# A change to a kernel

A Trainium2 kernel in Tile for eight cores. Each change is traced through the code before it is run; then its result is given, and at the end why.

## The inputs

From the reference program:

~~~python
kernel_name = 'mk_adj_resnorm_d1_adj_r2_4fe635'
_drawn_inputs = setup_float32
def setup_float32(seed: int=0):
    np.random.seed(seed)
    _w = jnp.asarray
    def _rec_inputs():
        import jax
        import jax.numpy as jnp
        _gk = jax.random.key(0)
        x = 7.22e-05 + 1 * jax.random.normal(jax.random.fold_in(_gk, 1), (32, 256, 256), jnp.float32)
        _a = jax.random.bernoulli(jax.random.fold_in(_gk, 2), 0.0625, (32, 256, 256))
        _a = jnp.logical_or(_a, jnp.swapaxes(_a, -1, -2))
        _a = jnp.logical_or(_a, jnp.eye(256, dtype=bool))
        _af = _a.astype(jnp.float32)
        _af = _af * jax.random.uniform(jax.random.fold_in(_gk, 3), (32, 256, 256), jnp.float32, 0.05, 1)
        adj = _af
        return (x, adj)
    x, adj = _rec_inputs()
    def _L0_gnn_setup():
        import jax, jax.numpy as jnp
        import numpy as np
        EMBED_DIM = 256
        NUM_HEADS = 8
        HEAD_DIM = EMBED_DIM // NUM_HEADS
        SCALE = HEAD_DIM ** (-0.5)
        B, S = (16, 512)
        key = jax.random.key(0)
        ks = jax.random.split(key, 12)
        init = lambda k, shape: jax.random.normal(k, shape, dtype=jnp.float32) * EMBED_DIM ** (-0.5)
        return {'x': jax.random.normal(ks[0], (B, S, EMBED_DIM), dtype=jnp.float32), 'adj_matrix': jax.random.uniform(ks[1], (B, S, S), dtype=jnp.float32), 'bond_matrix': jax.random.uniform(ks[2], (B, S, S), dtype=jnp.float32), 'Wq': init(ks[3], (EMBED_DIM, EMBED_DIM)), 'bq': jnp.zeros((EMBED_DIM,), jnp.float32), 'Wk': init(ks[4], (EMBED_DIM, EMBED_DIM)), 'bk': jnp.zeros((EMBED_DIM,), jnp.float32), 'Wv': init(ks[5], (EMBED_DIM, EMBED_DIM)), 'bv': jnp.zeros((EMBED_DIM,), jnp.float32), 'Wo': init(ks[6], (EMBED_DIM, EMBED_DIM)), 'bo': jnp.zeros((EMBED_DIM,), jnp.float32), 'seq_len': S}
    _L0_gnn_all = _L0_gnn_setup()
    _L0_gnn_in = {k: v for k, v in _L0_gnn_all.items() if k in ('Wq', 'bq', 'Wk', 'bk', 'Wv', 'bv', 'Wo', 'bo')}
    del _L0_gnn_all
    return {'x': x, 'adj': adj, 'L0_gnn_Wq': _L0_gnn_in['Wq'], 'L0_gnn_bq': _L0_gnn_in['bq'], 'L0_gnn_Wk': _L0_gnn_in['Wk'], 'L0_gnn_bk': _L0_gnn_in['bk'], 'L0_gnn_Wv': _L0_gnn_in['Wv'], 'L0_gnn_bv': _L0_gnn_in['bv'], 'L0_gnn_Wo': _L0_gnn_in['Wo'], 'L0_gnn_bo': _L0_gnn_in['bo']}
def setup_float32(seed=0):
    import zlib
    import numpy as np
    out = dict(_drawn_inputs(seed))
    spreads = {'L0_gnn_bq': (0.0, 0.457),
     'L0_gnn_bk': (0.0, 0.57),
     'L0_gnn_bv': (0.0, 0.1),
     'L0_gnn_bo': (0.0, 0.1)}
    factors = {}
    for name, (base, spread) in spreads.items():
        noise = np.random.default_rng([zlib.crc32(name.encode()), seed]).standard_normal(out[name].shape)
        drawn = base * np.exp(spread * noise) if base else spread * noise
        out[name] = jnp.asarray(drawn.astype(out[name].dtype))
    for name, factor in factors.items():
        out[name] = (out[name] * factor).astype(out[name].dtype)
    return out
def setup_inputs():
    return {k: jnp.asarray(v).astype(jnp.bfloat16) for k, v in setup_float32(0).items()}
~~~

## The kernel

This version passes the check below.

~~~python
from concourse import mybir
from concourse.masks import make_identity
from concourse.replica_groups import (
    CoreAddress,
    get_dma_mask_from_physical,
    logical_to_physical_core_id,
)
BF16 = mybir.dt.bfloat16
F32 = mybir.dt.float32
AF = mybir.ActivationFunctionType
ALU = mybir.AluOpType
AX = mybir.AxisListType
POOL = mybir.EngineType.Pool
SP = mybir.EngineType.SP
B, S, E, H, D = 4, 256, 256, 8, 32
EPS = 1e-5
SCALE2 = 2.0 * D ** -0.5
CORES = ("core_a", "core_b", "hbm")
def input_shard_spec():
    return {"x": (CORES, None, None), "adj": (CORES, None, None)}
def route_to_rank0(arm):
    rank = arm.logical % 8
    me = logical_to_physical_core_id(arm.logical, 0)
    dst = logical_to_physical_core_id(arm.logical - rank, 0)
    to = CoreAddress.from_physical(dst)
    return rank, to.pnc, to.rid, get_dma_mask_from_physical(me, dst)
def arrivals_at_rank0(arm):
    dst = logical_to_physical_core_id(arm.logical, 0)
    return sum(
        get_dma_mask_from_physical(logical_to_physical_core_id(arm.logical + r, 0), dst).bit_count()
        for r in range(1, 8)
    )
def kernel(tc, ins, outs):
    nc = tc.nc
    x, adj, out = ins["x"], ins["adj"], outs[0]
    L = B - 1
    with (
        tc.sbuf_pool(name="const", bufs=1) as const,
        tc.sbuf_pool(name="work", bufs=2) as work,
        tc.psum_pool(name="ps_s", bufs=2) as ps_s,
        tc.psum_pool(name="ps_m", bufs=3) as ps_m,
        tc.psum_pool(name="ps_c", bufs=1) as ps_c,
    ):
        xa = const.tile([128, B, 2, 2, E], BF16, name="xa")
        wn = {k: const.tile([128, 2, E], BF16, name=f"wn_{k}") for k in "qkvo"}
        wT = {k: const.tile([128, 2, E], BF16, name=f"wT_{k}") for k in "qkvo"}
        bias = const.tile([128, 4, 2], BF16, name="bias")
        bo2 = const.tile([128, E], BF16, name="bo2")
        ones = const.tile([128, 128], BF16, name="ones")
        half = const.tile([128, 2], F32, name="half")
        eps = const.tile([128, 1], F32, name="eps")
        ident = const.tile([128, 128], BF16, name="ident")
        cent = const.tile([128, 2, E], BF16, name="cent")
        warm = const.tile([128, 256], BF16, name="warm")
        xaT = [const.tile([128, 2, 2, S], BF16, name=f"xaT{b}") for b in range(B)]
        qT = [[const.tile([128, S], BF16, name=f"qT{b}{g}") for g in range(2)] for b in range(B)]
        kT = [[const.tile([128, S], BF16, name=f"kT{b}{g}") for g in range(2)] for b in range(B)]
        va = [const.tile([128, 2, H, D + 1], BF16, name=f"va{b}") for b in range(B)]
        rall = const.tile([128, B, 2, H], F32, name="rall")
        y = [const.tile([128, 2, E], BF16, name=f"y{b}") for b in range(L)]
        ylast = [const.tile([128, E], BF16, name=f"ylast{j}") for j in range(2)]
        land = const.tile([128, L, 7, 2, E], BF16, name="land")
        landlast = const.tile([128, 2, 7, E], BF16, name="landlast")
        def load(i, src, b0, b1):
            nc.sync.dma_start(
                out=xa[:, b0:b1, i], in_=src[b0:b1].rearrange("b (j p) e -> p b j e", p=128)
            )
        def load_w(k):
            nc.sync.dma_start(
                out=wn[k][:], in_=ins[f"L0_gnn_W{k}"][:, :].rearrange("(g p) e -> p g e", p=128)
            )
        nc.scalar.preload_act_table_set("natural_log_exp_and_others")
        nc.vector.memset(warm[:], 0.0)
        load(0, x, 0, 1)
        load_w("q")
        load_w("k")
        load(1, adj, 0, 1)
        load_w("v")
        load(0, x, 1, 2)
        load(1, adj, 1, 2)
        load_w("o")
        load(0, x, 2, 3)
        load(0, x, 3, 4)
        load(1, adj, 2, 3)
        load(1, adj, 3, 4)
        def load_bias(i):
            src = ins[f"L0_gnn_b{'qkvo'[i]}"]
            nc.gpsimd.dma_start(out=bias[:, i], in_=src[:].rearrange("(g p) -> p g", p=128))
        make_identity(nc, ident[:])
        load_bias(0)
        load_bias(1)
        load_bias(2)
        load_bias(3)
        nc.vector.memset(ones[:], 1.0)
        nc.vector.memset(bo2[:], 0.0)
        nc.gpsimd.memset(half[:], -0.5)
        nc.gpsimd.memset(eps[:], EPS)
        for b in range(B):
            nc.gpsimd.memset(va[b][:, :, :, D : D + 1], 1.0)
        nc.gpsimd.memset(cent[:], -1.0 / E)
        for g in range(2):
            nc.gpsimd.tensor_scalar(
                cent[:, g, g * 128 : (g + 1) * 128], ident[:], -1.0 / E, None, op0=ALU.add
            )
        def act_copy(o, i):
            nc.scalar.activation(o, i, AF.Copy)
        def dve_copy(o, i):
            nc.vector.tensor_copy(o, i)
        def transposes(p, src):
            for ec in range(2):
                for j in range(2):
                    nc.tensor.transpose(
                        p[:, ec, j * 128 : (j + 1) * 128], src[:, j, ec * 128 : (ec + 1) * 128], ident[:]
                    )
        def transpose4(dst, src, copy):
            p = ps_m.tile([128, 2, 256], BF16, name="pt4", tag="m")
            transposes(p, src)
            copy(dst, p[:])
        def transpose_xa(b, copy):
            p = ps_m.tile([128, 2, 2, 256], BF16, name="pt8", tag="m")
            for i in range(2):
                transposes(p[:, i], xa[:, b, i])
            copy(xaT[b][:], p[:])
        def proj_qk(which, b, gs, eng):
            i = "qk".index(which)
            dst = (qT, kT)[i][b]
            p = ps_m.tile([128, len(gs), S], F32, name="pq", tag="m")
            for n, g in enumerate(gs):
                for ec in range(2):
                    nc.tensor.matmul(
                        p[:, n], wT[which][:, ec, g * 128 : (g + 1) * 128], xaT[b][:, 0, ec],
                        start=ec == 0, stop=ec == 1,
                    )
            for n, g in enumerate(gs):
                bp = bias[:, i, g : g + 1]
                if eng == "act":
                    nc.scalar.activation(dst[g][:], p[:, n], AF.Identity, bias=bp)
                else:
                    nc.vector.tensor_scalar(dst[g][:], p[:, n], bp, None, op0=ALU.add)
        def proj_v(b, copy):
            p = ps_m.tile([128, 2, H, D], F32, name="pv", tag="m")
            for kc in range(2):
                for ec in range(2):
                    nc.tensor.matmul(
                        p[:, kc], xaT[b][:, 0, ec, kc * 128 : (kc + 1) * 128], wT["v"][:, ec],
                        start=ec == 0, stop=ec == 1,
                    )
            copy(va[b][:, :, :, 0:D], p[:])
        def prep_out(copy):
            p = ps_m.tile([128, 2, E], F32, name="pw", tag="m")
            for fc in range(2):
                for g in range(2):
                    nc.tensor.matmul(
                        p[:, fc], wn["o"][:, g, fc * 128 : (fc + 1) * 128], cent[:, g], start=g == 0, stop=g == 1
                    )
            copy(wT["o"][:], p[:])
        def prep_bias():
            p = ps_m.tile([1, E], F32, name="pb", tag="m")
            for g in range(2):
                nc.tensor.matmul(p[:], bias[:, 2, g : g + 1], wT["o"][:, g], start=g == 0, stop=False)
            for g in range(2):
                nc.tensor.matmul(p[:], bias[:, 3, g : g + 1], cent[:, g], start=False, stop=g == 1)
            dve_copy(bo2[0:1, :], p[:])
        def unit_mm(b, u):
            if b < L:
                s = ps_s.tile([128, 2, 2, S], F32, name="s", tag="s")
                for kc in range(2):
                    for hh in range(2):
                        g, r = divmod(2 * u + hh, 4)
                        rw = slice(32 * r, 32 * r + 32)
                        nc.tensor.matmul(
                            s[:, hh, kc], kT[b][g][rw, kc * 128 : (kc + 1) * 128], qT[b][g][rw, :],
                            start=True, stop=True,
                        )
            else:
                j, a = divmod(u, 2)
                s = ps_s.tile([128, 2, 2, 2, 128], F32, name="s2", tag="s")
                for g in range(2):
                    for kc in range(2):
                        for rr in range(2):
                            r = 2 * a + rr
                            rw = slice(32 * r, 32 * r + 32)
                            nc.tensor.matmul(
                                s[:, rr, g, kc], kT[b][g][rw, kc * 128 : (kc + 1) * 128],
                                qT[b][g][rw, j * 128 : (j + 1) * 128], start=True, stop=True,
                            )
            return s
        def unit_mult(b, u, s):
            if b < L:
                m = work.tile([128, 2, 2, S], BF16, name="m", tag="sm", bufs=3)
                nc.vector.tensor_tensor(
                    m[:], s[:], xaT[b][:, 1].unsqueeze(1).to_broadcast([128, 2, 2, S]), op=ALU.mult
                )
                return m
            j, a = divmod(u, 2)
            m = work.tile([128, 4, 2, 128], BF16, name="m2", tag="sm", bufs=3)
            n = 2 if u == 3 else 4
            for i in range(0, 4, n):
                nc.vector.tensor_tensor(
                    m[:, i : i + n], s[:].rearrange("p r g k q -> p (r g) k q")[:, i : i + n],
                    xaT[b][:, 1, :, j * 128 : (j + 1) * 128].unsqueeze(1).to_broadcast([128, n, 2, 128]),
                    op=ALU.mult,
                )
            return m
        def unit_exp(b, u, m, pT):
            if b < L:
                nc.scalar.activation(pT[:, 2 * u : 2 * u + 2], m[:], AF.Exp, scale=SCALE2)
                return
            j, a = divmod(u, 2)
            n = 2 if u == 3 else 4
            for i in range(0, 4, n):
                nc.scalar.activation(
                    pT[:, j, 4 * a + i : 4 * a + i + n], m[:, i : i + n], AF.Exp, scale=SCALE2
                )
        def pv_mm(b, j, pT, c, rows):
            for r in rows:
                for g in range(2):
                    h = 4 * g + r
                    for kc in range(2):
                        lhs = pT[:, h, kc, j * 128 : (j + 1) * 128] if b < L else pT[:, j, 2 * r + g, kc]
                        nc.tensor.matmul(c[:, h], lhs, va[b][:, kc, h], start=kc == 0, stop=kc == 1)
        def pv_norm(b, j, c, cn):
            r = rall[:, b, j].unsqueeze(2)
            nc.vector.reciprocal(r, c[:, :, D : D + 1])
            nc.vector.tensor_tensor(
                cn.rearrange("p (h d) -> p h d", d=D), c[:, :, 0:D], r.to_broadcast([128, H, D]), op=ALU.mult
            )
        def pv(b, j, pT, cn):
            c = ps_c.tile([128, H, D + 1], F32, name="c", tag="c")
            pv_mm(b, j, pT, c, range(4))
            pv_norm(b, j, c, cn)
        def ctx_T(js, cns, copy):
            n = 128 * len(js)
            pt = ps_m.tile([128, 2, n], BF16, name="pt", tag="m")
            for i in range(len(js)):
                for g in range(2):
                    nc.tensor.transpose(
                        pt[:, g, i * 128 : (i + 1) * 128], cns[i][:, g * 128 : (g + 1) * 128], ident[:]
                    )
            cT = work.tile([128, 2, n], BF16, name="cT", tag="cT")
            copy(cT[:], pt[:])
            return cT
        def out_res(b, js):
            o = ps_m.tile([128, len(js), E], F32, name="o", tag="m")
            for i, j in enumerate(js):
                for ec in range(2):
                    nc.tensor.matmul(
                        o[:, i], xaT[b][:, 0, ec, j * 128 : (j + 1) * 128], cent[:, ec],
                        start=i + ec == 0, stop=False,
                    )
                nc.tensor.matmul(o[:, i], ones[:], bo2[:], start=False, stop=False)
            return o
        def out_ctx(o, cT):
            for i in range(o.shape[1]):
                for g in range(2):
                    nc.tensor.matmul(
                        o[:, i], cT[:, g, i * 128 : (i + 1) * 128], wT["o"][:, g],
                        start=False, stop=g == 1 and i == o.shape[1] - 1,
                    )
        def norm_pool(b, o):
            oc = work.tile([128, 2, E], F32, name="oc", tag="oc")
            act_copy(oc[:], o[:])
            sq = work.tile([128, 2, E], F32, name="sq", tag="sq")
            ss = work.tile([128, 2], F32, name="ss", tag="ss")
            nc.gpsimd.tensor_tensor(sq[:], oc[:], oc[:], op=ALU.mult)
            w = E // 2
            while w:
                dst = sq[:, :, 0:w] if w > 1 else ss[:].unsqueeze(2)
                nc.gpsimd.tensor_tensor(dst, sq[:, :, 0:w], sq[:, :, w : 2 * w], op=ALU.add)
                w //= 2
            nc.gpsimd.tensor_scalar(ss[:], ss[:], 1.0 / E, EPS, op0=ALU.mult, op1=ALU.add)
            nc.gpsimd.tensor_tensor(ss[:], ss[:], half[:], op=ALU.pow)
            nc.gpsimd.tensor_tensor(
                y[b][:], oc[:], ss[:].unsqueeze(2).to_broadcast([128, 2, E]), op=ALU.mult
            )
        def stats_act(b, o):
            sq = work.tile([128, E], F32, name="sqa", tag="sqa")
            ss = work.tile([128, 2], F32, name="ssa", tag="ssa")
            for j in range(2):
                nc.scalar.activation(sq[:], o[:, j], AF.Square, accum_out=ss[:, j : j + 1])
            nc.gpsimd.tensor_scalar(ss[:], ss[:], 1.0 / E, EPS, op0=ALU.mult, op1=ALU.add)
            nc.gpsimd.tensor_tensor(ss[:], ss[:], half[:], op=ALU.pow)
            return ss
        def scale_act(b, o, ss):
            for j in range(2):
                nc.scalar.activation(y[b][:, j], o[:, j], AF.Copy, scale=ss[:, j : j + 1])
        def norm_dve(o, dst):
            st = work.tile([128, 6], F32, name="st", tag="st")
            mv = work.tile([128, 2], F32, name="mv", tag="mv")
            nc.vector.bn_stats(st[:], o)
            nc.vector.bn_aggr(mv[:], st[:])
            nc.scalar.activation(mv[:, 1:2], mv[:, 1:2], AF.Ln, bias=eps[:])
            nc.scalar.activation(mv[:, 1:2], mv[:, 1:2], AF.Exp, scale=-0.5)
            nc.vector.tensor_scalar(dst, o, mv[:, 0:1], mv[:, 1:2], op0=ALU.subtract, op1=ALU.mult)
        def norm_act(o, dst):
            sq = work.tile([128, E], F32, name="sql", tag="sqa")
            ss = work.tile([128, 1], F32, name="ssl", tag="ssl")
            nc.scalar.activation(sq[:], o, AF.Square, accum_out=ss[:])
            nc.scalar.activation(ss[:], ss[:], AF.Ln, scale=1.0 / E, bias=eps[:])
            nc.scalar.activation(ss[:], ss[:], AF.Exp, scale=-0.5)
            nc.scalar.activation(dst, o, AF.Copy, scale=ss[:])
        with tc.collective(
            replica_groups=[list(range(8))], shared_outs=[land[:], landlast[:]], sems=B + 1
        ) as cc:
            waited = []
            def ship(sem, src, mine, slot, landing, theirs):
                for arm in tc.SwitchCoreId([POOL, SP], n=128):
                    rank, pnc, rid, mask = route_to_rank0(arm)
                    if rank:
                        cc.remote_dma(
                            slot(rank - 1), src, remote_sem=cc.sems[sem],
                            pid=pnc, routing_id=rid, dma_engine_mask=mask,
                        )
                    else:
                        if not waited:
                            cc.wait_entry_barrier(synchronizes=[land[:], landlast[:]])
                        nc.sync.dma_start(out=mine, in_=src)
                        cc.wait_inc(cc.sems[sem], arrivals_at_rank0(arm), acquire=[landing])
                        for dst, part in theirs:
                            nc.sync.dma_start(out=dst, in_=part)
                waited.append(1)
            out_bj = out.rearrange("(r b) (j p) e -> b j p r e", b=B, p=128)
            def ship_batch(b):
                ship(
                    b, y[b][:], out[b].rearrange("(j p) e -> p j e", p=128),
                    lambda r: land[:, b, r], land[:, b],
                    [(out_bj[b, j][:, 1:8], land[:, b, :, j]) for j in range(2)],
                )
            def ship_last(j):
                ship(
                    L + j, ylast[j][:], out[L, j * 128 : (j + 1) * 128],
                    lambda r: landlast[:, j, r], landlast[:, j],
                    [(out_bj[L, j][:, 1:8], landlast[:, j])],
                )
            pTs, cns, hold = {}, {}, {}
            def attend_pv(p, j):
                if j == 0:
                    cns[p] = work.tile([128, 2, E], BF16, name="cn", tag="cn")
                pv(p, j, pTs[p], cns[p][:, j])
            def attend_T(p, copy):
                hold[p] = ctx_T((0, 1), [cns[p][:, 0], cns[p][:, 1]], copy)
            def attend_out(p):
                o = out_res(p, (0, 1))
                out_ctx(o, hold[p])
                norm_pool(p, o)
                ship_batch(p)
            def last_cn(j):
                cns[L, j] = work.tile([128, E], BF16, name="cnl", tag="cnl")
                return cns[L, j][:]
            def warmup(n):
                wp = ps_m.tile([128, 256], F32, name="wp", tag="m")
                for _ in range(n):
                    nc.tensor.matmul(wp[:], warm[:, 0:128], warm[:], start=True, stop=True)
            def side(b, u):
                if b == 0:
                    if u == 0:
                        proj_qk("q", 0, (1,), "act")
                        proj_qk("k", 0, (1,), "act")
                        transpose4(wT["v"][:], wn["v"], act_copy)
                    if u == 1:
                        transpose_xa(1, dve_copy)
                        proj_v(0, act_copy)
                    if u == 2:
                        proj_qk("q", 1, (0, 1), "act")
                        proj_qk("k", 1, (0, 1), "dve")
                    if u == 3:
                        prep_out(dve_copy)
                        proj_v(1, act_copy)
                    return
                p = b - 1
                if b < L:
                    if u == 0:
                        if p > 0:
                            attend_out(p - 1)
                        transpose_xa(b + 1, dve_copy)
                        if p == 0:
                            prep_bias()
                    if u == 1:
                        proj_qk("q", b + 1, (0, 1), "act")
                        attend_pv(p, 0)
                    if u == 2:
                        proj_qk("k", b + 1, (0, 1), "act")
                        attend_pv(p, 1)
                    if u == 3:
                        attend_T(p, dve_copy)
                        proj_v(b + 1, act_copy)
                else:
                    if u == 0:
                        attend_out(p - 1)
                        attend_pv(p, 0)
                    if u == 1:
                        attend_pv(p, 1)
                        attend_T(p, dve_copy)
                        hold["o"] = out_res(p, (0, 1))
                    if u == 2:
                        out_ctx(hold["o"], hold[p])
                        hold["ss"] = stats_act(p, hold["o"])
                        pv(L, 0, pTs[L], last_cn(0))
                    if u == 3:
                        hold["c"] = ps_c.tile([128, H, D + 1], F32, name="c", tag="c")
                        pv_mm(L, 1, pTs[L], hold["c"], (0, 1))
            with tc.manual_schedule(
                engines={mybir.EngineType.PE, mybir.EngineType.DVE, mybir.EngineType.Activation}
            ):
                warmup(10)
                transpose4(xaT[0][:, 0], xa[:, 0, 0], dve_copy)
                warmup(2)
                transpose4(wT["q"][:], wn["q"], act_copy)
                warmup(1)
                transpose4(wT["k"][:], wn["k"], dve_copy)
                warmup(1)
                transpose4(xaT[0][:, 1], xa[:, 0, 1], dve_copy)
                proj_qk("q", 0, (0,), "act")
                proj_qk("k", 0, (0,), "dve")
                units = [(b, u) for b in range(B) for u in range(4)]
                s_next = unit_mm(0, 0)
                for i, (b, u) in enumerate(units):
                    if u == 0:
                        if b < L:
                            pTs[b] = work.tile([128, H, 2, S], BF16, name="pT", tag="pT")
                        else:
                            pTs[b] = work.tile([128, 2, H, 2, 128], BF16, name="pT2", tag="pT")
                    m = unit_mult(b, u, s_next)
                    if i + 1 < len(units):
                        s_next = unit_mm(*units[i + 1])
                    side(b, u)
                    unit_exp(b, u, m, pTs[b])
                cT = ctx_T((0,), [cns[L, 0][:]], dve_copy)
                o = [out_res(L, (j,)) for j in range(2)]
                out_ctx(o[0], cT)
                norm_dve(o[0][:, 0], ylast[0][:])
                ship_last(0)
                pv_mm(L, 1, pTs[L], hold["c"], (2, 3))
                scale_act(L - 1, hold["o"], hold["ss"])
                ship_batch(L - 1)
                pv_norm(L, 1, hold["c"], last_cn(1))
                cT = ctx_T((1,), [cns[L, 1][:]], dve_copy)
                out_ctx(o[1], cT)
                norm_act(o[1][:, 0], ylast[1][:])
                ship_last(1)
~~~

## The check

Each version is built for the chip and then run in the instruction-level simulator with its race detector on. The run must end, and the outputs must be finite and agree with the reference within bounds. A version can fail by a data race, a semaphore race, a deadlock, NaN or inf, wrong values, a read of memory that it has not written, or a refusal by the build. The simulator fills memory that was never written with NaN and refuses most reads of bytes that still belong to an earlier tile. Tile gives a tile its slot at its first write; tiles of one tag take their slots in the order in which the code first writes them, while other ready work may be reordered; a deadlock over slots is found when the kernel is built.

## Change 1, to the kernel above

~~~diff
--- before.py
+++ after.py
@@ -121,6 +121,11 @@
             for i in range(2):
                 transposes(p[:, i], xa[:, b, i])
             copy(xaT[b][:], p[:])
+        def transpose_w(k, g, copy):
+            p = ps_m.tile([128, 2, 128], BF16, name="ptw", tag="m")
+            for ec in range(2):
+                nc.tensor.transpose(p[:, ec], wn[k][:, g, ec * 128 : (ec + 1) * 128], ident[:])
+            copy(wT[k][:, :, g * 128 : (g + 1) * 128], p[:])
         def proj_qk(which, b, gs, eng):
             i = "qk".index(which)
             dst = (qT, kT)[i][b]
@@ -160,7 +165,7 @@
                 nc.tensor.matmul(p[:], bias[:, 2, g : g + 1], wT["o"][:, g], start=g == 0, stop=False)
             for g in range(2):
                 nc.tensor.matmul(p[:], bias[:, 3, g : g + 1], cent[:, g], start=False, stop=g == 1)
-            dve_copy(bo2[0:1, :], p[:])
+            act_copy(bo2[0:1, :], p[:])
         def unit_mm(b, u):
             if b < L:
                 s = ps_s.tile([128, 2, 2, S], F32, name="s", tag="s")
@@ -225,8 +230,12 @@
             nc.vector.tensor_tensor(
                 cn.rearrange("p (h d) -> p h d", d=D), c[:, :, 0:D], r.to_broadcast([128, H, D]), op=ALU.mult
             )
-        def pv(b, j, pT, cn):
-            c = ps_c.tile([128, H, D + 1], F32, name="c", tag="c")
+        def pv_tile(alt=False):
+            if alt:
+                return ps_m.tile([128, H, D + 1], F32, name="cm", tag="m")
+            return ps_c.tile([128, H, D + 1], F32, name="c", tag="c")
+        def pv(b, j, pT, cn, alt=False):
+            c = pv_tile(alt)
             pv_mm(b, j, pT, c, range(4))
             pv_norm(b, j, c, cn)
         def ctx_T(js, cns, copy):
@@ -241,7 +250,10 @@
             copy(cT[:], pt[:])
             return cT
         def out_res(b, js):
-            o = ps_m.tile([128, len(js), E], F32, name="o", tag="m")
+            if b < L:
+                o = ps_m.tile([128, len(js), E], F32, name="o", tag="m")
+            else:
+                o = ps_s.tile([128, 4, E], F32, name="ol", tag="s")[:, 0 : len(js)]
             for i, j in enumerate(js):
                 for ec in range(2):
                     nc.tensor.matmul(
@@ -281,6 +293,13 @@
             nc.gpsimd.tensor_scalar(ss[:], ss[:], 1.0 / E, EPS, op0=ALU.mult, op1=ALU.add)
             nc.gpsimd.tensor_tensor(ss[:], ss[:], half[:], op=ALU.pow)
             return ss
+        def norm_mixed(b, o):
+            oc = work.tile([128, 2, E], F32, name="oc", tag="oc")
+            ss = stats_act(b, o)
+            act_copy(oc[:], o[:])
+            nc.gpsimd.tensor_tensor(
+                y[b][:], oc[:], ss[:].unsqueeze(2).to_broadcast([128, 2, E]), op=ALU.mult
+            )
         def scale_act(b, o, ss):
             for j in range(2):
                 nc.scalar.activation(y[b][:, j], o[:, j], AF.Copy, scale=ss[:, j : j + 1])
@@ -333,16 +352,15 @@
                     [(out_bj[L, j][:, 1:8], landlast[:, j])],
                 )
             pTs, cns, hold = {}, {}, {}
-            def attend_pv(p, j):
+            def attend_pv(p, j, alt=False):
                 if j == 0:
                     cns[p] = work.tile([128, 2, E], BF16, name="cn", tag="cn")
-                pv(p, j, pTs[p], cns[p][:, j])
+                pv(p, j, pTs[p], cns[p][:, j], alt)
             def attend_T(p, copy):
                 hold[p] = ctx_T((0, 1), [cns[p][:, 0], cns[p][:, 1]], copy)
-            def attend_out(p):
-                o = out_res(p, (0, 1))
-                out_ctx(o, hold[p])
-                norm_pool(p, o)
+            def attend_out(p, norm):
+                out_ctx(hold["o", p], hold[p])
+                norm(p, hold["o", p])
                 ship_batch(p)
             def last_cn(j):
                 cns[L, j] = work.tile([128, E], BF16, name="cnl", tag="cnl")
@@ -352,29 +370,32 @@
                 for _ in range(n):
                     nc.tensor.matmul(wp[:], warm[:, 0:128], warm[:], start=True, stop=True)
             def side(b, u):
-                if b == 0:
-                    if u == 0:
+                p = b - 1
+                if u == 0:
+                    if b == 0:
+                        transpose_w("q", 1, act_copy)
+                        transpose_w("k", 1, act_copy)
                         proj_qk("q", 0, (1,), "act")
                         proj_qk("k", 0, (1,), "act")
-                        transpose4(wT["v"][:], wn["v"], act_copy)
+                        return
+                    if p > 0:
+                        attend_out(p - 1, norm_pool if b < L else norm_mixed)
+                    if b < L:
+                        transpose_xa(b + 1, dve_copy)
+                    proj_v(b, act_copy)
+                    if b == 1:
+                        prep_bias()
+                elif b == 0:
                     if u == 1:
                         transpose_xa(1, dve_copy)
-                        proj_v(0, act_copy)
+                        transpose4(wT["v"][:], wn["v"], act_copy)
                     if u == 2:
                         proj_qk("q", 1, (0, 1), "act")
                         proj_qk("k", 1, (0, 1), "dve")
                     if u == 3:
                         prep_out(dve_copy)
-                        proj_v(1, act_copy)
-                    return
-                p = b - 1
-                if b < L:
-                    if u == 0:
-                        if p > 0:
-                            attend_out(p - 1)
-                        transpose_xa(b + 1, dve_copy)
-                        if p == 0:
-                            prep_bias()
+                        proj_v(0, act_copy)
+                elif b < L:
                     if u == 1:
                         proj_qk("q", b + 1, (0, 1), "act")
                         attend_pv(p, 0)
@@ -383,35 +404,30 @@
                         attend_pv(p, 1)
                     if u == 3:
                         attend_T(p, dve_copy)
-                        proj_v(b + 1, act_copy)
+                        hold["o", p] = out_res(p, (0, 1))
                 else:
-                    if u == 0:
-                        attend_out(p - 1)
+                    if u == 1:
                         attend_pv(p, 0)
-                    if u == 1:
-                        attend_pv(p, 1)
+                        attend_pv(p, 1, alt=True)
+                        hold["o", p] = out_res(p, (0, 1))
+                    if u == 2:
                         attend_T(p, dve_copy)
-                        hold["o"] = out_res(p, (0, 1))
-                    if u == 2:
-                        out_ctx(hold["o"], hold[p])
-                        hold["ss"] = stats_act(p, hold["o"])
+                        out_ctx(hold["o", p], hold[p])
+                        hold["ss"] = stats_act(p, hold["o", p])
                         pv(L, 0, pTs[L], last_cn(0))
                     if u == 3:
-                        hold["c"] = ps_c.tile([128, H, D + 1], F32, name="c", tag="c")
+                        hold["c"] = pv_tile(alt=True)
                         pv_mm(L, 1, pTs[L], hold["c"], (0, 1))
             with tc.manual_schedule(
                 engines={mybir.EngineType.PE, mybir.EngineType.DVE, mybir.EngineType.Activation}
             ):
                 warmup(10)
                 transpose4(xaT[0][:, 0], xa[:, 0, 0], dve_copy)
-                warmup(2)
-                transpose4(wT["q"][:], wn["q"], act_copy)
-                warmup(1)
-                transpose4(wT["k"][:], wn["k"], dve_copy)
-                warmup(1)
-                transpose4(xaT[0][:, 1], xa[:, 0, 1], dve_copy)
+                transpose_w("q", 0, act_copy)
+                transpose_w("k", 0, dve_copy)
                 proj_qk("q", 0, (0,), "act")
                 proj_qk("k", 0, (0,), "dve")
+                transpose4(xaT[0][:, 1], xa[:, 0, 1], dve_copy)
                 units = [(b, u) for b in range(B) for u in range(4)]
                 s_next = unit_mm(0, 0)
                 for i, (b, u) in enumerate(units):
@@ -431,7 +447,7 @@
                 norm_dve(o[0][:, 0], ylast[0][:])
                 ship_last(0)
                 pv_mm(L, 1, pTs[L], hold["c"], (2, 3))
-                scale_act(L - 1, hold["o"], hold["ss"])
+                scale_act(L - 1, hold["o", L - 1], hold["ss"])
                 ship_batch(L - 1)
                 pv_norm(L, 1, hold["c"], last_cn(1))
                 cT = ctx_T((1,), [cns[L, 1][:]], dve_copy)
~~~

### Trace

1. The diff, in order.
 - `transpose_w`: new tile `ptw`, [128,2,128] BF16, tag "m"; writes half of `wT[k]`.
 - `prep_bias`: the copy into `bo2[0:1, :]` moves from DVE to ACT.
 - `pv_tile` / `pv(..., alt)`: the PV accumulator may come from `ps_m` tag "m" instead of `ps_c`.
 - `out_res`: for b == L the tile is `ol`, [128,4,E] F32, tag "s", sliced.
 - `norm_mixed`: Square sums on ACT, copy to `oc`, scaling on GpSimd.
 - `attend_out(p, norm)` takes `hold["o", p]`, made earlier.
 - `side`: reorders `transpose_w`, `transpose4` of v, `proj_v`, `out_res`, `attend_pv`.
 - Prologue: fewer warmups, half transposes of q and k, the `xaT[0][:, 1]` transpose later.
 - Tail: key `hold["o", L - 1]`.

2. `transpose_w` indices. `wn[p, g, e]` holds W[g*128+p, e]. The old path writes `p[:, ec, j*128:...]` from `src[:, j, ec*128:...]`; the new one writes `p[:, ec]` from `wn[k][:, g, ec*128:...]` and copies to `wT[k][:, :, g*128:(g+1)*128]`. With g in the role of j the bytes are the same. Transposes are BF16 into 128-element dense runs, 256 bytes each, so the whole-word pairing of 2-byte transposes in PSUM places each element correctly. Source and destination of the copy are both [128,2,128].

3. Are both halves of `wT` written before they are read? The prologue writes g=0, then `proj_qk("q", 0, (0,), ...)` reads `wT[...][:, ec, 0:128]`. At (0,0), `transpose_w("q", 1, act_copy)` and the k line precede `proj_qk("q", 0, (1,), "act")`. Heads 0 to 3 are g=0, so `unit_mm(0,0)` and `unit_mm(0,1)` need only g=0. `unit_mm(0,2)` is issued at i=1, after `side(0,0)` wrote `qT[0][1]` and `kT[0][1]`. `transpose4(xaT[0][:, 1], ...)` still precedes `unit_mult(0,0)`. Every read has an earlier writer.

4. The moved v path. `wT["v"]` is written at (0,1); `proj_v(0)` reads it at (0,3). `proj_v(b, act_copy)` then runs at (1,0), (2,0) and (3,0), where `xaT[b]` is already present from (b-1,0), or from (0,1) for b=1. The first reads of `va`: `va[0]` at (1,1), `va[1]` at (2,1), `va[2]` at (3,1), `va[3]` at (3,2). Each follows its write. The ones column comes from the unchanged memset.

5. `prep_bias` runs at (1,0), after `prep_out` at (0,3) filled `wT["o"]`. The first reader of `bo2`, `out_res(0, ...)`, now runs at (1,3). ACT may read PSUM and write BF16 to SBUF; the partition start is 0 on both sides. The DVE memset of `bo2` precedes it, and the dependency over the tile orders the two engines.

6. PSUM space. `s` is 2*2*256*4 = 4096 bytes, two banks; `ol` is 4*256*4 = 4096, the same. Two slots of tag "s" take four banks, three of "m" take three, and "c" takes one: eight. `cm` is 8*33*4 = 1056 bytes, so it fits one "m" bank; `ptw` is 512 bytes. Nothing grows.

7. Does tag "m" jam at the long-lived tiles? In batches 1 and 2, `hold["o", p]` is first written at (p+1,3), after `pt` was copied out, and released by ACT reads at (p+2,0). Until the next side call only "s" tiles are written. At (2,0) `attend_out` comes before `transpose_xa` and `proj_v`, so at most one long tile is live and two slots turn over.
 At (3,1): `c` in `ps_c`, then `cm` in "m", released by `pv_norm`, then `hold["o",2]`. At (3,2): `pt`, copied by DVE. At (3,3): `hold["c"]` from "m". Live now: `hold["o",2]` and `hold["c"]`, leaving one slot.
 In the tail, `ctx_T((0,), ...)` uses that slot and its DVE copy frees it. Both `out_res(L, (j,))` use tag "s". `ctx_T((1,), ...)` comes after `scale_act` and `pv_norm`, and could use the third slot anyway. No tile waits on a reader issued later.

8. Would a strict rotation of slots change that? The earlier kernel held `hold["o"]` in "m" while `pt`, `o[0]` and `o[1]`, the third tile after it, were written, with its release only at `scale_act` afterwards. That order passes, so allocation takes a free slot. The new tail needs no more than this.

9. Tag "s" in the tail: `unit_mm(3,3)` is issued at i=14 and no unit is issued at i=15. `ol` for j=0 needs `unit_mult(3,2)` done, and j=1 needs `unit_mult(3,3)`; both precede it in DVE order. `o.shape[1]` is 1 for the slice, so `out_ctx` ends with `stop` at i=0, and `o[0][:, 0]` is [128,E]. The only written part, `[:, 0:1]`, is the only part read.

10. Accumulation flags. `out_res` starts with `start=i + ec == 0`, which clears the bank; the j=1 region then overwrites on clear bits and later adds. Does anything start another group in that bank between `out_res` at (b,3) and `out_ctx` at (b+1,0)? The bank belongs to the live tile, so other matmuls go elsewhere. The Trainium skill's PSUM page limits a `first_mm` clear to its own bank and quadrants, so no partial sum is lost. The same holds for `hold["c"]`: rows (0,1) then (2,3) open and close each head in turn, and a clear leaves finished data.

11. PV inputs. At (3,1) all four exps of `pTs[2]` have been issued. At (3,2) `pv(L, 0, ...)` needs exps of units 0 and 1, issued by i=13. At (3,3) rows 0 and 1 need `pT[:, 1, 0:4]`, exp of unit 2, issued at i=14. Rows 2 and 3 follow the loop. Tag "pT" has two slots: `pTs[3]` needs `pTs[1]` read at (2,1) and (2,2), which precede it.

12. `norm_mixed(1, o)`: `oc` gets its slot at `act_copy`, after the Squares. GpSimd reads `oc` and `ss`, both SBUF, never PSUM. `stats_act` applies 1/E, EPS and pow -0.5, the formula of `norm_pool`. Tag "ssa" has two slots: batch 1 is freed after its scaling, and batch 2 is held to `scale_act`. Tag "oc" holds batches 0 and 1 in two slots. The "sqa" writes are all on ACT.

13. Semaphores and ships. The order remains batch 0 at (2,0), batch 1 at (3,0), last 0, batch 2, last 1, with one semaphore each. `y[1]` is fully written before `ship_batch(1)`. The dictionary keys match: `hold["o",0]` from (1,3), `hold["o",1]` from (2,3), `hold["o",2]` from (3,1), read in the tail as `hold["o", L - 1]`. No wait was added or removed.

14. Weighing. The riskiest new access is `hold["c"]` living in "m" beside `hold["o",2]`. It closes because `out_res` for b == L moved to `ps_s.tile([128, 4, E], F32, name="ol", tag="s")`, which leaves one "m" slot for the two context transposes. The formulas agree with the earlier form throughout. The forecast is a pass, with remaining doubt about slot handling in the build.

Verdict before the run: it passes the check (chance of passing: 90 in 100).

### Result

The version passed the check.

## Why change 1 passed

A near version deadlocked:

~~~text
concourse.bass_interp.DeadlockException: Deadlock detected!
Tile o_1125 (needed by I-1126, InstMatmult from kernel.py::256) is waiting for a slot of tag 'm' of pool 'ps_m' (bufs=3); all of that tag's slots are held by cm_1105, o_1045, o_1121.
If the tiles on a line above must be live at the same time, raise bufs= for their tag or give some of them another tag.
Core 0, ins I-1127, InstMatmult from kernel.py::256 deadlocked waiting for instruction I-1126, InstMatmult from kernel.py::256 to start in instruction I-1127
Core 0, ins I-1128, InstMatmult from kernel.py::260 deadlocked waiting for instruction I-1127, InstMatmult from kernel.py::256 to start in instruction I-1128
[cut]
~~~

From that version to this one:

~~~diff
--- before.py
+++ after.py
@@ -251,5 +251,8 @@
             return cT
         def out_res(b, js):
-            o = ps_m.tile([128, len(js), E], F32, name="o", tag="m")
+            if b < L:
+                o = ps_m.tile([128, len(js), E], F32, name="o", tag="m")
+            else:
+                o = ps_s.tile([128, 4, E], F32, name="ol", tag="s")[:, 0 : len(js)]
             for i, j in enumerate(js):
                 for ec in range(2):
~~~

The tightest place is tag "m" of `ps_m`, which has three slots. From side call (3,3) on, two of them stay taken. `hold["o", 2]`, written at (3,1), is released only by `scale_act(L - 1, ...)` in the tail, and `hold["c"] = pv_tile(alt=True)` only by `pv_norm(L, 1, hold["c"], ...)`, later still.

The tail also opens `o = [out_res(L, (j,)) for j in range(2)]`, two tiles read only after their `out_ctx`. With the branch `o = ps_s.tile([128, 4, E], F32, name="ol", tag="s")[:, 0 : len(js)]` they go to tag "s", whose last unit tiles are already consumed by `unit_mult`. One "m" slot then serves the context transposes.

In the near version both were "m" tiles. The message names the holders `cm_1105, o_1045, o_1121` and the waiter `o_1125`: by the order of the code these are `hold["c"]`, `hold["o", 2]`, the first tail tile and the second; the numbers between `o_1121` and `o_1125` fit the three matmuls of one `out_res(L, (j,))`. On TensorE the second tile's first matmul stands ahead of `out_ctx(o[0], cT)` and of rows 2 and 3 of `pv_mm`, so neither `norm_dve` nor `pv_norm` can free its tile; `scale_act` stands on ScalarE behind the Ln and Exp of that `norm_dve`, so nothing could release a slot. The rule, that a tile takes a free slot at its first write and otherwise waits, is shown by the message; the order is the code's.

The trace in hindsight. The forecast was right. Step 7 decided it: it counted `hold["o",2]` and `hold["c"]` as live, "leaving one slot", and noted that both tail `out_res` tiles use tag "s". Step 9 checked that tag "s" is free by then. Step 14 named the line that separates this version from the deadlocked one. Step 8 inferred that a free slot is taken, rather than a strict rotation, from the earlier kernel passing; the near version's message, which lists tiles as holders of all slots, agrees with that. The pass settles the doubt left in step 14 about slot handling in the build. Nothing was run on a chip.

To carry over. When a long-lived PSUM accumulator moves to a shared tag in a manually ordered kernel, count the tiles of that tag live at each later first write, and check that a release precedes it.
